# A change to a kernel

A Trainium2 kernel in raw Bass. Each change is traced through the code before it is run; then its result is given, and at the end why.

## The inputs

From the reference program:

~~~python
kernel_name = 'mk_hybrid_d1_jaxref_r8_58bbe9'
~~~

The reference program's inputs, by name, type and shape:

~~~text
L0_attn_a_x: float32 [16, 256, 128]
L0_attn_a_wq: float32 [16, 64, 128]
L0_attn_a_wk: float32 [16, 64, 128]
L0_attn_a_wv: float32 [16, 64, 128]
L0_attn_a_wo: float32 [128, 1024]
L0_attn_b_Wq: float32 [128, 128]
L0_attn_b_Wk: float32 [128, 128]
L0_attn_b_Wv: float32 [128, 128]
L0_attn_b_Wo: float32 [128, 128]
L0_attn_b_bo: float32 [128]
L0_ffn_slot_init: float32 [64, 128]
L0_ffn_w1: float32 [256, 64]
L0_ffn_b1: float32 [64]
L0_ffn_w2: float32 [64, 64]
L0_ffn_b2: float32 [64]
L0_ffn_tau: float32 [1]
L0_ffn_Wih: float32 [384, 128]
L0_ffn_Whh: float32 [384, 128]
L0_ffn_bih: float32 [384]
L0_ffn_bhh: float32 [384]
L0_ffn_wq: float32 [128, 32]
L0_ffn_bq: float32 [32]
L0_ffn_wk: float32 [128, 32]
L0_ffn_bk: float32 [32]
L0_ffn_wv: float32 [128, 128]
L0_ffn_bv: float32 [128]
L0_ffn_ln_g: float32 [128]
L0_ffn_ln_b: float32 [128]
L0_ffn_wvp: float32 [128, 128]
L0_ffn_bvp: float32 [128]
L0_ffn_wo: float32 [128, 128]
L0_ffn_bo: float32 [128]
~~~

## The kernel

This version passes the check below. Parts that the changes do not touch are left out, as marked.

~~~python
import concourse.bass as bass
from concourse import mybir
from contextlib import ExitStack
import numpy as np
F32 = mybir.dt.float32
F16 = mybir.dt.float16
BF16 = mybir.dt.bfloat16
ACT = mybir.ActivationFunctionType
ALU = mybir.AluOpType
X_AXIS = mybir.AxisListType.X
NB, SEQ, D = 16, 256, 128
NT = NB * SEQ // 128
QT = SEQ // 128
H = 16
EA = 64
EB = D // H
GA = H // 4
NS, TOPK, DQ, DH = 64, 8, D // 4, D // 2
EPS = 1e-5
V_UP = 32.0
CHUNKS = 2
CB = NB // CHUNKS
CT = CB * QT
PAIRS = CB // 2
MASKED = -1e30
TAKEN = -3e38
W = EA + 1
ROLLS = H // 2
class Chain:
    def __init__(self, eng, sem):
        self.eng, self.sem, self.count, self.looped = eng, sem, 0, 0
    def link(self, ins):
        self.count += 1
        ins.then_inc(self.sem, 1)
        self.eng.wait_ge(self.sem, self.looped + self.count)
    def enter(self, trip, per):
        self.looped, self.before, self.per = trip * per, self.count, per
    def leave(self, trips):
        assert self.count - self.before == self.per, (self.count - self.before, self.per)
        self.looped, self.count = 0, self.before + trips * self.per
def a_steps(first=False, last=False):
    steps = []
    for g in range(GA):
        prepare = not (last and g == GA - 1)
        begun = not (first and g == 0)
        def put(cond, *new):
            steps.extend((kind, g, n) for kind, n in new if cond)
# ... lines 48 to 69 left out
def b_steps(par, former=True, before=True, ahead=True, ahead2=True):
    one, two = ahead, ahead2
    steps = []
    def put(cond, *names):
        if cond:
            steps.extend((n[0], par, n[1]) if isinstance(n, tuple) else (n, par, 0) for n in names)
    put(True, "soft")
    put(two, "norm")
    put(one, "v", ("roll", 0), ("roll", 1))
    put(before, "yt")
    put(former, ("gather", 1), "normal")
    put(two, "apply")
# ... lines 82 to 85 left out
    put(True, "sumexp")
    put(one, ("roll", 4), ("dots", 0), ("roll", 5))
    put(before, "add")
    put(one, ("roll", 6), ("flip", 0))
    put(two, "xt")
    put(one, ("roll", 7), ("dots", 1))
    put(True, ("gather", 0))
    put(two, "qk")
    put(one, ("flip", 1))
    return steps
A_PROLOGUE = [("norm", 3, 0), ("apply", 3, 0), ("xt", 3, 0), ("qk", 3, 0), ("qk", 3, 1), ("lo", 3, 0),
              ("lo", 3, 1), ("masks", 3, 0), ("max", 3, 0), ("v", 3, 0), ("vlo", 3, 0), ("masks", 3, 1), ("max", 3, 1)]
A_EPILOGUE = [("turn", 0, 0), ("pv", 0, 0), ("pv", 0, 1), ("normal", 0, 0), ("turn", 1, 0), ("project", 1, 0)]
B_PROLOGUE = [("norm", 0, 0), ("apply", 0, 0), ("xt", 0, 0), ("qk", 0, 0), ("v", 1, 0)]
for m in range(ROLLS):
    B_PROLOGUE += [("roll", 1, m)] + ([("dots", 1, m // 4)] if m % 4 == 3 else [])
B_PROLOGUE += [("flip", 1, 0), ("flip", 1, 1), ("norm", 1, 0), ("apply", 1, 0), ("xt", 1, 0), ("qk", 1, 0)]
B_EPILOGUE = [("yt", 0, 0), ("project", 0, 0), ("gather", 0, 1), ("normal", 0, 0), ("ffn_stats", 0, 0), ("add", 0, 0),
              ("ffn_apply", 0, 0), ("yt", 1, 0), ("project", 1, 0), ("add", 1, 0)]
R_STEPS = ("qk", "v", "turn", "project", "xt", "yt")
def fills_of(steps):
    return [s for s in steps if s[0] in R_STEPS]
A_PLAN = [(A_PROLOGUE, -1, None), (a_steps(first=True), 0, None), (a_steps(), 1, NB - 2),
          (a_steps(last=True), NB - 1, None), (A_EPILOGUE, NB, None)]
B_PLAN = [(B_PROLOGUE, -1, None), (b_steps(0, former=False, before=False) + b_steps(1, before=False), 0, None),
# ... lines 111 to 113 left out
F_PLAN = [("stats", 1), ("hidden", 0), ("apply", 1), ("logits", 0), ("hidden", 1),
          ("logits", 1), ("top", 0), ("alpha", 0), ("read", 0), ("top", 1), ("slots", 0), ("inputs", 0), ("alpha", 1),
          ("read", 1), ("gates", 0), ("slots", 1), ("inputs", 1)]
LATER = ["gates", "candidate", "new", "qkv", "scores", "probs", "attend", "ynorm", "values", "out"]
# ... lines 118 to 120 left out
class Fill:
    def __init__(self, number, looped, former):
        self.bank, self.count, self.former = number % 2, number + 1 + looped, former
def run_plan(eng, plan, do, chain=None, per=0):
    number, history = 0, []
    for steps, index, trips in plan:
        mine = fills_of(steps)
        if trips:
            assert len(mine) % 2 == 0 and [f[0] for f in history[-2:]] == mine[-2:]
            with eng.Fori(0, trips) as i:
                if chain:
                    chain.enter(i, per)
                past, k = [(f, index - 1 + i) for f in mine[-2:]], 0
                for step in steps:
                    fill = None
                    if step[0] in R_STEPS:
                        fill = Fill(number + k, i * len(mine), past[-2])
                        past.append((step, index + i))
                        k += 1
                    do(step, index + i, fill)
            if chain:
                chain.leave(trips)
            history += [(f, index + trips - 1) for f in mine]
            number += trips * len(mine)
        else:
            for step in steps:
                fill = None
                if step[0] in R_STEPS:
                    fill = Fill(number, 0, history[-2] if len(history) >= 2 else None)
                    history.append((step, index))
                    number += 1
                do(step, index, fill)
PACK_NAMES = {
# ... lines 154 to 160 left out
def build(nc, x_in, w_in, shapes, scratch, out):
    ctx = ExitStack()
    with ctx:
        def sb(name, shape, dt=F32, stage=ctx):
            return stage.enter_context(nc.sbuf_tensor(name, shape, dt))
        def sem(name):
            return ctx.enter_context(nc.semaphore(name))
# ... lines 168 to 177 left out
                    **dict(zip("ab", shape[1:-1])))
                column += size
        ident, identb = w["ident"], w["identb"]
        ones = sb("ones", [128, 128])
        a_wqk_h, a_wqk_l = sb("a_wqk_h", [128, 8, 2, 128], F16), sb("a_wqk_l", [128, 8, 2, 128], F16)
        a_wv_h, a_wv_l = sb("a_wv_h", [128, H * EA], F16), sb("a_wv_l", [128, H * EA], F16)
        b_w_h, b_w_l = sb("b_w_h", [128, 3, 128], F16), sb("b_w_l", [128, 3, 128], F16)
# ... lines 185 to 192 left out
        X = sb("X", [128, NT, D])
        stats, mv = sb("stats", [128, NT, 6]), sb("mv", [128, NT, 2])
        veps, rstd = sb("veps", [128, NT]), sb("rstd", [128, NT])
        zeros, minus_m, shift = sb("zeros", [128, QT]), sb("minus_m", [128, QT]), sb("shift", [128, QT])
# ... lines 197 to 203 left out
        with ExitStack() as in_f:
# ... lines 205 to 208 left out
            CHUNK_BUFFERS = {
# ... lines 210 to 230 left out
        b_qt = sb("b_qt", [128, 2, SEQ])
        b_kh, b_kl = sb("b_kh", [128, 2, SEQ], F16), sb("b_kl", [128, 2, SEQ], F16)
        b_prod = sb("b_prod", [128, ROLLS, 2, SEQ])
        b_st = sb("b_st", [128, 2, 2 * SEQ])
        b_v = sb("b_v", [128, 2, QT, EB, 2 * H])
        b_e = sb("b_e", [128, 2, QT, H, H])
        b_m, b_rs = sb("b_m", [128, QT, H]), sb("b_rs", [128, 2, QT, H])
        b_w8 = sb("b_w8", [128, QT, H, EB, H])
        b_s = sb("b_s", [128, 2, QT, H * EB])
        b_o = sb("b_o", [128, QT, H, EB])
        b_y, b_yt = sb("b_y", [128, 2, QT, D]), sb("b_yt", [128, SEQ])
        banks = ctx.enter_context(nc.psum_tensor("PS", [128, 8, 512], F32))
        PS = [banks[:, i, :] for i in range(8)]
        R, T, M, O = PS[0:2], PS[2:4], PS[4:6], PS[6:8]
        TT, MM, OO = banks[:, 2:4, :], banks[:, 4:6, :], banks[:, 6:8, :]
# ... lines 246 to 250 left out
        set_mm, set_ev, consts_set = sem("set_mm"), sem("set_ev"), sem("consts_set")
        def mm3(pe, dst, ah, al, bh, bl, start, stop):
            pe.matmul(dst, ah, bh, start=start, stop=False, skip_group_check=True)
            pe.matmul(dst, ah, bl, start=False, stop=False, skip_group_check=True)
            return pe.matmul(dst, al, bh, start=False, stop=stop, skip_group_check=True)
        def wait(eng, semaphore, value):
            if not (isinstance(value, int) and value <= 0):
                eng.wait_ge(semaphore, value)
        def one_tile(t):
            return slice(t, t + 1) if isinstance(t, int) else bass.ds(t, 1)
        def norm_stats(dve, link, X, tile, n, o=0):
            for t in range(n):
                ins = dve.bn_stats(stats[:, o + t, :], X[:, one_tile(tile + t), :].rearrange("p a d -> p (a d)"))
            link(ins)
            dve.memset(gate[:, :], 0.0)
            for t in range(n):
                ins = dve.bn_aggr(mv[:, o + t, :], stats[:, o + t, :])
            return ins
        def norm_rstd(pool, link, n, o=0):
            link(pool.tensor_tensor(veps[:, o:o + n], mv[:, o:o + n, 1], eps[:, 0:n], ALU.add))
            return pool.tensor_tensor(rstd[:, o:o + n], veps[:, o:o + n], minus_half[:, 0:n], ALU.pow)
        def norm_apply(dve, X, tile, n, dst, o=0):
            for t in range(n):
                ins = dve.tensor_scalar(dst[:, t, 0:D], X[:, one_tile(tile + t), :].rearrange("p a d -> p (a d)"),
                                        mv[:, o + t, 0:1], rstd[:, o + t:o + t + 1], ALU.subtract, ALU.mult)
            return ins
# ... lines 277 to 281 left out
        def early_norm(dve, link, kind, rep):
            k = rep * CHUNKS + 1
            if kind == "ffn_stats":
                norm_stats(dve, link, X, 0, CT, CT).then_inc(f["stats"], 1)
            else:
                dve.wait_ge(f["rstd"], k)
                norm_apply(dve, X, 0, CT, f_xs[0], CT).then_inc(f["normed"], 1)
        def early_rstd(pool, link, rep):
            pool.wait_ge(f["stats"], rep * CHUNKS + 1)
            norm_rstd(pool, link, CT, CT).then_inc(f["rstd"], 1)
# ... lines 292 to 298 left out
        def a_read(step, b):
            kind, g, j = step
            u = GA * b + g
            return {"qk": (a_lo, 2 * (u + 1) + j + 1), "v": (a_values, u + 2),
                    "turn": (a_turned, u - 1), "project": (a_added, b), "xt": (a_xl, b + 2)}[kind]
        def half(par):
            return slice(64 * par, 64 * par + 64)
# ... lines 306 to 415 left out
            def do(step, b, fill):
                kind, g, j = step
                u = GA * b + g
                me, nx = g % 2, (g + 1) % 2
                if kind in ("xt", "qk", "v", "turn"):
                    act.wait_ge(a_filled, fill.count)
                    src = R[fill.bank]
                if kind == "xt":
                    act.activation(xh[:, :], src[:, 0:SEQ], ACT.Copy).then_inc(a_xh, 1)
                elif kind == "qk":
                    act.activation(a_qk_h[:, nx, j, :, :].rearrange("p z t -> p (z t)"), src[:, :],
                                   ACT.Copy).then_inc(a_hi, 1)
                elif kind == "v":
                    act.activation(a_vh[:, (g + 1) % GA, :, :, 0:EA], src[:, :].rearrange("p (t h e) -> p t h e", t=QT, h=4),
                                   ACT.Copy).then_inc(a_vhi, 1)
                elif kind == "exps":
                    act.wait_ge(a_exp_mm, 2 * u + j + 1)
                    act.activation((a_p0, a_p1)[j][:, me, :, :, :].rearrange("p a h q -> p a (h q)"),
                                   TT[:, :, 0:512 - 256 * j], ACT.Exp, scale=EA ** -0.5)
                elif kind == "exph":
                    act.activation((a_ph0, a_ph1)[j][:, me, :, :, :].rearrange("p a h q -> p a (h q)"),
                                   TT[:, :, 0:512 - 256 * j], ACT.Exp, scale=EA ** -0.5).then_inc(a_exped, 1)
                elif kind == "turn":
                    c = 2 * ((g - 2) % GA)
                    act.activation(a_ot[:, c:c + 2, :], src[:, :].rearrange("p (c t) -> p c t", c=2),
                                   ACT.Copy).then_inc(a_turned, 1)
            run_plan(act, A_PLAN, do)
        def a_vector(dve, chain):
            link, split = chain.link, {}
            def do(step, b, fill):
                kind, g, j = step
                u = GA * b + g
                me, nx = g % 2, (g + 1) % 2
                if kind in ("ffn_stats", "ffn_apply"):
                    early_norm(dve, link, kind, 0)
                elif kind == "norm":
                    if isinstance(b, int) and b == 0:
                        dve.wait_ge(x_late, 16)
                    norm_stats(dve, link, X, (b + 1) * QT, QT).then_inc(a_stats, 1)
                elif kind == "apply":
                    dve.wait_ge(a_rstd, b + 2)
                    norm_apply(dve, X, (b + 1) * QT, QT, xn).then_inc(a_normed, 1)
                elif kind == "xt":
                    dve.wait_ge(a_xh, b + 2)
                    dve.tensor_tensor(xl[:, :], R[fill.bank][:, 0:SEQ], xh[:, :], ALU.subtract).then_inc(a_xl, 1)
                elif kind == "qk":
                    split[j] = fill.bank
                elif kind == "lo":
                    dve.wait_ge(a_hi, 2 * (u + 1) + j + 1)
                    dve.tensor_tensor(a_qk_l[:, nx, j, :, :].rearrange("p z t -> p (z t)"), R[split[j]][:, :],
                                      a_qk_h[:, nx, j, :, :].rearrange("p z t -> p (z t)"),
                                      ALU.subtract).then_inc(a_lo, 1)
                elif kind == "v":
                    split[2] = fill.bank
                elif kind == "vlo":
                    dve.wait_ge(a_vhi, u + 2)
                    dve.tensor_tensor(a_vl[:, (g + 1) % GA, :, :, :], R[split[2]][:, :].rearrange("p (t h e) -> p t h e", t=QT, h=4),
                                      a_vh[:, (g + 1) % GA, :, :, 0:EA], ALU.subtract).then_inc(a_values, 1)
                elif kind == "max":
                    dve.wait_ge(a_max_mm, 2 * (u + 1) + j + 1)
                    dve.tensor_reduce(a_nm[:, nx, j, :].rearrange("p (a h) -> p a h", a=2)[:, :, 0:2],
                                      MM[:, :, 0:256 * (j + 1)].rearrange("p a (h k) -> p a h k", h=2),
                                      X_AXIS, ALU.max, negate=True).then_inc(a_maxed, 1)
                elif kind == "maxrow":
                    dve.wait_ge(a_row_mm, u + 1)
                    dve.tensor_copy(a_nmt[:, me, :], a_row[:, 0:SEQ]).then_inc(a_maxrow, 1)
                elif kind == "normal":
                    dve.wait_ge(a_pv, 2 * u)
                    o = OO[:, :, 0:4 * W].rearrange("p q (h e) -> p q h e", h=4)
                    link(dve.reciprocal(a_rs[:, :, :], o[:, :, :, EA:EA + 1].rearrange("p q h a -> p q (h a)")))
                    dve.tensor_tensor(a_o[:, nx, :, :, :], o[:, :, :, 0:EA],
                                      a_rs[:, :, :].unsqueeze(3).to_broadcast([128, QT, 4, EA]),
                                      ALU.mult).then_inc(a_normal, 1)
                elif kind == "project":
                    dve.wait_ge(a_filled, fill.count)
                    xb = X[:, bass.ds((b - 1) * QT, QT), :]
                    dve.tensor_tensor(xb, R[fill.bank][:, 0:SEQ].rearrange("p (t d) -> p t d", t=QT), xb,
                                      ALU.add).then_inc(a_added, 1)
            run_plan(dve, A_PLAN, do, chain, 1 + GA)
            dve.wait_ge(a_added, NB)
        def a_gpsimd(pool, chain):
            def do(step, b, fill):
                kind, g, j = step
                u = GA * b + g
                if kind == "ffn_stats":
                    early_rstd(pool, chain.link, 0)
                elif kind == "norm":
                    pool.wait_ge(a_stats, b + 2)
                    norm_rstd(pool, chain.link, QT).then_inc(a_rstd, 1)
                elif kind == "exph":
                    pool.wait_ge(a_exped, 2 * u + j + 1)
                    p, ph, pl = ((a_p0, a_ph0, a_pl0), (a_p1, a_ph1, a_pl1))[j]
                    pool.tensor_tensor(*(n[:, g % 2, :, :, :].rearrange("p a h q -> p (a h q)") for n in (pl, p, ph)),
                                       ALU.subtract).then_inc(a_split, 1)
            run_plan(pool, A_PLAN, do, chain, 1)
        b_filled = sem("b_filled")
        b_stats, b_rstd, b_normed = sem("b_stats"), sem("b_rstd"), sem("b_normed")
        b_xh, b_xl, b_hi, b_lo, b_values = sem("b_xh"), sem("b_xl"), sem("b_hi"), sem("b_lo"), sem("b_values")
        b_rolled, b_multiplied, b_dotted = sem("b_rolled"), sem("b_multiplied"), sem("b_dotted")
        b_shifted, b_exped, b_weighed, b_normal = sem("b_shifted"), sem("b_exped"), sem("b_weighed"), sem("b_normal")
        b_raised, b_flipped = sem("b_raised"), sem("b_flipped")
        b_gathered, b_summed, b_divided = sem("b_gathered"), sem("b_summed"), sem("b_divided")
        b_stored, b_loaded, b_turned, b_added = sem("b_stored"), sem("b_loaded"), sem("b_turned"), sem("b_added")
        def rolled_values(par, t, h0, n):
            v = b_v[:, par, t, 0:1, h0:h0 + 1]
            return bass.AP(v.tensor, v.offset, [list(v.ap[0]), [1, n], [2 * H, EB], [1, H]])
        def rolled_exps(par, t, h0, n):
            x = b_e[:, par, t, h0:h0 + 1, 0:1]
            return bass.AP(x.tensor, x.offset, [list(x.ap[0]), [H, n], [0, EB], [1, H]])
        def b_read(step, i):
            kind, par, j = step
            b = 2 * i + par
            return {"qk": (b_lo, b + 3), "v": (b_values, b + 2), "yt": (b_turned, b - 1), "project": (b_added, b - 1),
                    "xt": (b_xl, b + 3)}[kind]
        def b_tensor(pe):
            def do(step, i, fill):
# ... lines 532 to 534 left out
                if fill:
                    dst = R[fill.bank]
                    if fill.former:
                        wait(pe, *b_read(*fill.former))
                if kind == "xt":
                    pe.wait_ge(b_normed, b + 3)
                    for t in range(QT):
                        ins = pe.transpose(dst[:, t * 128:(t + 1) * 128], xn[:, t, :], ident[:, :])
                    ins.then_inc(b_filled, 1)
                elif kind == "qk":
                    pe.wait_ge(b_xl, b + 3)
                    for z in range(2):
                        ins = mm3(pe, dst[:, z * SEQ:(z + 1) * SEQ], b_w_h[:, z, :], b_w_l[:, z, :],
                                  xh[:, :], xl[:, :], z == 0, z == 1)
                    ins.then_inc(b_filled, 1)
                elif kind == "v":
                    for t in range(QT):
                        tok = slice(t * 128, t * 128 + 128)
                        ins = mm3(pe, dst[:, t * 128:(t + 1) * 128], xh[:, tok], xl[:, tok],
                                  b_w_h[:, 2, :], b_w_l[:, 2, :], t == 0, t == 1)
                    ins.then_inc(b_filled, 1)
                elif kind == "roll":
                    m = ROLLS * (b + 1) + j
                    if j == 0:
                        pe.wait_ge(b_lo, b + 2)
                    wait(pe, b_multiplied, m - 1)
                    for e in range(2):
                        pe.matmul(T[j % 2][:, e * SEQ:(e + 1) * SEQ], w["roll"][:, 2 * j + e, :], b_kh[:, nx, :],
# ... lines 563 to 566 left out
                elif kind == "dots":
                    pe.wait_ge(b_multiplied, ROLLS * (b + 1) + 4 * j + 4)
                    wait(pe, b_raised, 2 * b + j + 1)
                    for n in range(4):
                        ins = pe.matmul(M[j][32 * n:32 * n + 32, :], w["heads"][:, :],
                                        b_prod[:, 4 * j + n, :, :].rearrange("p e t -> p (e t)"), start=True, stop=True)
                    ins.then_inc(b_dotted, 1)
                elif kind == "flip":
                    pe.wait_ge(b_raised, 2 * (b + 1) + j + 1)
                    if j == 0:
                        wait(pe, b_shifted, b)
                    for t in range(QT):
                        for e in range(2):
                            ins = pe.matmul(O[nx][:, t * 256 + 128 * j:t * 256 + 128 * j + 128]
                                            .rearrange("p (n e h) -> p n e h", n=4, e=2)[:, :, e, :],
                                            b_st[:, j, e * SEQ + t * 128:e * SEQ + t * 128 + 128],
                                            ident[:, :].rearrange("p (n h) -> p n h", n=4)[:, :, 0:H],
                                            start=True, stop=True)
                    ins.then_inc(b_flipped, 1)
                elif kind == "yt":
                    pe.wait_ge(b_loaded, 16 * (b - 1))
                    for t in range(QT):
                        ins = pe.transpose(dst[:, t * 128:(t + 1) * 128], b_y[:, par, t, :], ident[:, :])
                    ins.then_inc(b_filled, 1)
                elif kind == "project":
                    pe.wait_ge(b_turned, b - 1)
                    for t in range(QT):
                        out_t = dst[:, t * 128:(t + 1) * 128]
                        pe.matmul(out_t, b_yt[:, t * 128:(t + 1) * 128], w["b_wo"][:, :], start=True, stop=False)
                        ins = pe.matmul(out_t, ones[0:1, :], w["b_bo"][:, :], start=False, stop=True)
                    ins.then_inc(b_filled, 1)
            run_plan(pe, B_PLAN, do)
        def b_scalar(act):
            def do(step, i, fill):
                kind, par, j = step
                b = 2 * i + par
                if kind in ("xt", "qk", "v", "yt"):
                    act.wait_ge(b_filled, fill.count)
                    src = R[fill.bank]
                if kind == "xt":
                    act.activation(xh[:, :], src[:, 0:SEQ], ACT.Copy).then_inc(b_xh, 1)
                elif kind == "qk":
                    act.activation(b_qt[:, par, :], src[:, 0:SEQ], ACT.Copy)
                    act.activation(b_kh[:, par, :], src[:, SEQ:2 * SEQ], ACT.Copy).then_inc(b_hi, 1)
                elif kind == "apply":
                    act.wait_ge(b_rstd, b + 3)
                    for t in range(QT):
                        ins = act.activation(xn[:, t, :], X[:, one_tile((b + 2) * QT + t), :].rearrange("p a d -> p (a d)"),
                                             ACT.Identity, scale=rstd[:, t:t + 1], bias=shift[:, t:t + 1])
                    ins.then_inc(b_normed, 1)
                elif kind == "v":
                    wait(act, b_weighed, 2 * b)
                    for n in range(2):
                        ins = act.activation(b_v[:, 1 - par, :, :, n * H:(n + 1) * H],
                                             src[:, 0:SEQ].rearrange("p (t h e) -> p t e h", t=QT, h=H), ACT.Copy)
                    ins.then_inc(b_values, 1)
                elif kind == "dots":
                    act.wait_ge(b_dotted, 2 * (b + 1) + j + 1)
                    act.activation(b_st[:, j, :], M[j][:, :], ACT.Copy).then_inc(b_raised, 1)
                elif kind == "soft":
                    act.wait_ge(b_shifted, b + 1)
                    act.activation(b_e[:, par, :, :, :], b_e[:, par, :, :, :], ACT.Exp, scale=EB ** -0.5).then_inc(b_exped, 1)
                elif kind == "yt":
                    act.activation(b_yt[:, :], src[:, 0:SEQ], ACT.Copy).then_inc(b_turned, 1)
            run_plan(act, B_PLAN, do)
        def b_vector(dve, chain):
            link, bank = chain.link, [None]
            def do(step, i, fill):
                kind, par, j = step
                b = 2 * i + par
                if kind in ("ffn_stats", "ffn_apply"):
                    early_norm(dve, link, kind, 1)
                elif kind == "norm":
                    norm_stats(dve, link, X, (b + 2) * QT, QT).then_inc(b_stats, 1)
                elif kind == "xt":
                    dve.wait_ge(b_xh, b + 3)
                    dve.tensor_tensor(xl[:, :], R[fill.bank][:, 0:SEQ], xh[:, :], ALU.subtract).then_inc(b_xl, 1)
                elif kind == "qk":
                    dve.wait_ge(b_hi, b + 3)
                    dve.tensor_tensor(b_kl[:, par, :], R[fill.bank][:, SEQ:2 * SEQ], b_kh[:, par, :],
                                      ALU.subtract).then_inc(b_lo, 1)
                elif kind == "roll":
                    dve.wait_ge(b_rolled, ROLLS * (b + 1) + j + 1)
                    if j % 4 == 0:
                        wait(dve, b_dotted, 2 * b + j // 4 + 1)
                    dve.tensor_tensor(b_prod[:, j, :, :], T[j % 2][:, :].rearrange("p (e t) -> p e t", e=2),
                                      b_qt[:, 1 - par, :].unsqueeze(1).to_broadcast([128, 2, SEQ]),
                                      ALU.mult).then_inc(b_multiplied, 1)
                elif kind == "soft":
                    dve.wait_ge(b_flipped, 2 * (b + 1))
                    sc = O[par][:, :].rearrange("p (t s h) -> p t h s", t=QT, s=H)
                    link(dve.tensor_reduce(b_m[:, :, :], sc, X_AXIS, ALU.max))
                    dve.tensor_tensor(b_e[:, par, :, :, :], sc, b_m[:, :, :].unsqueeze(3).to_broadcast([128, QT, H, H]),
                                      ALU.subtract).then_inc(b_shifted, 1)
                elif kind == "sumexp":
                    dve.wait_ge(b_exped, b + 1)
                    link(dve.tensor_reduce(b_rs[:, par, :, :], b_e[:, par, :, :, :],
                                           X_AXIS, ALU.add))
                    dve.reciprocal(b_rs[:, par, :, :].rearrange("p t h -> p (t h)"),
                                   b_rs[:, par, :, :].rearrange("p t h -> p (t h)")).then_inc(b_divided, 1)
                elif kind == "gather":
                    dve.wait_ge(b_weighed, 2 * b if j else 2 * b + 1)
                    ins = dve.tensor_reduce(b_s[:, par ^ j, j, :], b_w8[:, j, :, :, :].rearrange("p h e s -> p (h e) s"),
                                            X_AXIS, ALU.add)
                    ins.then_inc((b_gathered, b_summed)[j], 1)
                elif kind == "project":
                    bank[0] = R[fill.bank], fill.count
                elif kind == "add":
                    projected, count = bank[0]
                    dve.wait_ge(b_filled, count)
                    xb = X[:, bass.ds((b - 2) * QT, QT), :]
                    ins = dve.tensor_tensor(xb, projected[:, 0:SEQ].rearrange("p (t d) -> p t d", t=QT), xb, ALU.add)
                    ins.then_inc(b_added, 1)
            run_plan(dve, B_PLAN, do, chain, 2 * 3)
            dve.wait_ge(b_added, NB)
        def b_gpsimd(pool, chain):
            def do(step, i, fill):
                kind, par, j = step
                b = 2 * i + par
                if kind == "ffn_stats":
                    early_rstd(pool, chain.link, 1)
                elif kind == "norm":
                    pool.wait_ge(b_stats, b + 3)
                    pool.tensor_tensor(minus_m[:, :], zeros[:, :], mv[:, 0:QT, 0], ALU.subtract)
                    chain.link(norm_rstd(pool, chain.link, QT))
                    pool.tensor_tensor(shift[:, :], minus_m[:, :], rstd[:, 0:QT], ALU.mult).then_inc(b_rstd, 1)
                elif kind == "normal":
                    pool.wait_ge(b_summed, b)
                    pool.wait_ge(b_divided, b)
                    wait(pool, b_stored, 32 * (b - 1))
                    pool.tensor_tensor(b_o[:, :, :, :].rearrange("p t h e -> p (t h) e"),
                                       b_s[:, 1 - par, :, :].rearrange("p t (h e) -> p (t h) e", e=EB),
                                       b_rs[:, 1 - par, :, :].rearrange("p t h -> p (t h)").unsqueeze(2)
                                       .to_broadcast([128, QT * H, EB]), ALU.mult).then_inc(b_normal, 1)
                elif kind == "weigh":
                    if j == 0:
                        pool.wait_ge(b_exped, b + 1)
                        pool.wait_ge(b_values, b + 1)
                        wait(pool, b_gathered, b)
                    else:
                        wait(pool, b_summed, b)
                    pool.tensor_tensor(b_w8[:, j, :, :, :], rolled_values(par, j, 0, H), rolled_exps(par, j, 0, H),
                                       ALU.mult).then_inc(b_weighed, 1)
            run_plan(pool, B_PLAN, do, chain, 2 * 2)
        GROUPS = CT // 4
        def f_order(t):
            b, q = divmod(t, QT)
            return (b // 2) * 4 + q * 2 + b % 2
        def f_plan(do, rep):
            for kind, c in F_PLAN:
                do(kind, c, c + rep * CHUNKS + 1)
        def f_banks(c):
            return PS[4 * c:4 * c + 4], (PS[6:8], PS[4:6])[c]
        def f_tensor(pe, rep):
            def do(kind, c, k):
                v = chunk[c]
                B, L = f_banks(c)
# ... lines 724 to 817 left out
            def router(pe, c, k, n):
                pe.wait_ge(f["xt_ev"], (k - 1) * GROUPS + n + 1)
                wait(pe, f["gelu"], (k - 1) * GROUPS + n - 1 if (c or n >= 2) else 0)
                pe.matmul(PS[2 + n % 2][0:DH, :], w["w1a"][:, :], f_xt[:, n * 512:(n + 1) * 512],
                          start=True, stop=True).then_inc(f["h_mm"], 1)
            f_plan(do, rep)
        def f_scalar(act, rep):
            def do(kind, c, k):
                v = chunk[c]
                B = f_banks(c)[0]
                if kind == "hidden":
                    for n in range(GROUPS + 1):
                        if n < GROUPS:
                            act.wait_ge(f["xt_mm"], (k - 1) * GROUPS + n + 1)
                            act.activation(f_xt[:, n * 512:(n + 1) * 512], PS[n % 2][:, :], ACT.Copy).then_inc(f["xt_ev"], 1)
                        if n == 0 and c:
                            act.wait_ge(f["logit_mm"], k - 1)
                        if n >= 1:
                            act.wait_ge(f["h_mm"], (k - 1) * GROUPS + n)
                            act.activation(f_h[0:DH, (n - 1) * 512:n * 512], PS[2 + (n - 1) % 2][0:DH, :], ACT.Gelu,
                                           bias=c1[:, :]).then_inc(f["gelu"], 1)
                elif kind == "alpha":
                    act.wait_ge(f["shifted"], k)
                    act.activation(f_e[:, :, :], f_e[:, :, :], ACT.Exp).then_inc(f["logit_exp"], 1)
                elif kind == "read":
                    act.wait_ge(f["alt_mm"], k)
                    for n in range(2):
                        ins = act.activation(v["alt"][:, 4 * n:4 * n + 4, :].rearrange("p a s -> p (a s)"), B[2 + n][:, :],
                                             ACT.Copy)
                    ins.then_inc(f["alt_ev"], 1)
                elif kind == "inputs":
                    act.wait_ge(f["sit_mm"], k)
                    act.activation(v["sit"][:, :], B[0][:, :], ACT.Copy).then_inc(f["sit"], 1)
                elif kind == "gates":
                    act.wait_ge(f["gates"], k)
                    act.activation(v["r"][:, :], v["r"][:, :], ACT.Tanh, scale=0.5)
                    act.activation(v["zg"][:, :], v["zg"][:, :], ACT.Tanh, scale=0.5).then_inc(f["gates_tanh"], 1)
                elif kind == "candidate":
                    act.wait_ge(f["n_in"], k)
                    act.activation(v["n"][:, :], v["n"][:, :], ACT.Tanh, bias=w["bih"][:, 2:3]).then_inc(f["n_tanh"], 1)
                elif kind == "qkv":
                    act.wait_ge(f["qk_mm"], k)
                    act.activation(v["q"][:, :], B[0][0:DQ, :], ACT.Identity, bias=w["bqk"][0:DQ, :]).then_inc(f["q"], 1)
                elif kind == "scores":
                    act.wait_ge(f["score"], k)
                    act.activation(v["s"][:, :, :], v["s"][:, :, :], ACT.Exp, scale=DQ ** -0.5).then_inc(f["score_exp"], 1)
                elif kind == "probs":
                    act.wait_ge(f["pt_mm"], k)
                    act.activation(v["pt"][:, :], B[0][:, :], ACT.Copy).then_inc(f["pt"], 1)
                elif kind == "ynorm":
                    act.wait_ge(f["yt_mm"], k)
                    act.activation(v["yt"][:, :], B[2][:, :], ACT.Copy).then_inc(f["yt"], 1)
            f_plan(do, rep)
        def f_vector(dve, rep, chain):
            link = chain.link
            def pairs(ap):
                return ap.rearrange("p (a d) -> p a d", a=PAIRS)
            def slots(ap):
                return ap.rearrange("p (b s) -> p b s", s=NS)
            def do(kind, c, k):
                v = chunk[c]
                B, L = f_banks(c)
# ... lines 880 to 978 left out
                elif kind == "out":
                    for n in range(4):
# ... lines 981 to 984 left out
                        dve.tensor_tensor(xs, B[n][:, :].rearrange("p (a e) -> p a e", a=2), xs,
                                          ALU.add).then_inc(f["added"], 1)
            f_plan(do, rep)
            dve.wait_ge(f["added"], (rep + 1) * CHUNKS * 4)
        def f_gpsimd(pool, rep, chain):
            def do(kind, c, k):
                if kind == "stats":
                    pool.wait_ge(f["stats"], k)
                    norm_rstd(pool, chain.link, CT).then_inc(f["rstd"], 1)
                elif kind == "attend":
                    pool.wait_ge(f["ystats"], k)
                    norm_rstd(pool, chain.link, PAIRS, c * CT).then_inc(f["yrstd"], 1)
            f_plan(do, rep)
        def set_tensor(pe):
# ... lines 999 to 1008 left out
            pe.matmul(PS[5][:, 0:128], cmid_rows[:, :], w["wo"], start=True, stop=False)
            pe.matmul(PS[5][:, 0:128], ones[0:1, :], w["bo"], start=False, stop=True).then_inc(set_mm, 1)
            pe.wait_ge(consts_set, 1)
        def set_vector(dve, link):
# ... lines 1013 to 1020 left out
            dve.tensor_copy(bv_rows[:, :], PS[3][:, 0:128])
            dve.tensor_scalar(wcomb[:, :], PS[7][:, 0:128], w["ln_g"], None, ALU.mult).then_inc(set_ev, 1)
            link(dve.scalar_tensor_tensor(inv_tau[:, 0:1], w["tau"], -1.0, w["tau"], ALU.mult, ALU.max))
            link(dve.tensor_scalar(inv_tau[:, 0:1], inv_tau[:, 0:1], 0.1, None, ALU.add))
            link(dve.reciprocal(inv_tau[:, 1:2], inv_tau[:, 0:1]))
            dve.tensor_scalar(w2s[:, :], w["w2b"], inv_tau[:, 1:2], None, ALU.mult)
            link(dve.tensor_copy(b_w_h[:, :, :], w["b_wqkv"]))
            dve.tensor_tensor(b_w_l[:, :, :], w["b_wqkv"], b_w_h[:, :, :], ALU.subtract)
            dve.wait_ge(set_mm, 2)
            dve.tensor_tensor(c1[:, :], PS[4][0:DH, 0:1], w["b1"], ALU.add)
            dve.tensor_copy(crow[:, :], PS[5][:, 0:128]).then_inc(consts_set, 1)
        block = ctx.enter_context(nc.Block())
        @block.sync
        def _(sp):
            early = 2 * QT
            sp.dma_start(X[:, 0:early, :], x_in[:, 0:early, :]).then_inc(x_early, 16)
            for n in ("first", "masks"):
                sp.dma_start(packs[n][:, :], w_in[n]).then_inc(a_loaded, 16)
            sp.dma_start(X[:, early:NT, :], x_in[:, early:NT, :]).then_inc(x_late, 16)
            for n in ("rest", "rolls"):
                sp.dma_start(packs[n][:, :], w_in[n]).then_inc(w_loaded, 16)
            for b in range(NB):
                slot = scratch[b % 2]
                sp.wait_ge(b_normal, b + 1)
                if b >= 2:
                    sp.wait_ge(b_loaded, 16 * (b - 1))
# ... lines 1047 to 1050 left out
                if b >= 2:
                    sp.wait_ge(b_turned, b - 1)
                sp.dma_start(b_y[:, b % 2, :, :], slot.rearrange("(t g) s e -> t (g s e)", t=QT)
                             .rearrange("t (p d) -> p t d", d=D)).then_inc(b_loaded, 16)
# ... lines 1055 to 1077 left out
        def _(act):
            act.wait_ge(dve_set, 1)
            a_scalar(act)
            act.wait_ge(consts_set, 1)
            f_scalar(act, 0)
            b_scalar(act)
            f_scalar(act, 1)
# ... lines 1085 to 1103 left out
        def _(pe):
            pe.wait_ge(pool_set, 1)
            pe.wait_ge(dve_set, 1)
            a_tensor(pe)
            set_tensor(pe)
            f_tensor(pe, 0)
            b_tensor(pe)
            f_tensor(pe, 1)
# ... lines 1112 to 1115 left out
    roll = np.zeros((128, H, 128), np.float16)
# ... lines 1117 to 1129 left out
def kernel(**inputs):
    import concourse.bacc as bacc
    from concourse.bass_utils import run_bass_kernel_spmd
    def get(name):
        return np.asarray(inputs[name])
    def ffn(name):
        return get("L0_ffn_" + name)
    def column(v):
        return v.reshape(-1, 1)
    def flat_t(v):
        return v.reshape(H * EA, D).T
# ... lines 1141 to 1165 left out
    x_in = nc.dram_tensor("x_dram", list(x.shape), F32, kind="ExternalInput").ap()
    w_in = {}
    for pack, names in PACK_NAMES.items():
# ... lines 1169 to 1175 left out
        w_in[pack] = nc.dram_tensor(pack + "_dram", list(a.shape), mybir.dt.from_np(a.dtype), kind="ExternalInput").ap()
    out = nc.dram_tensor("out_dram", list(x.shape), F32, kind="ExternalOutput").ap()
    scratch = nc.dram_tensor("scratch_dram", [2, H, SEQ, EB], F32, kind="Internal").ap()
# ... lines 1179 to 1182 left out
~~~

## The check

Each version is built for the chip and then run in the instruction-level simulator with its race detector on. The run must end, and the outputs must be finite and agree with the reference within bounds. A version can fail by a data race, a semaphore race, a deadlock, NaN or inf, wrong values, a read of memory that it has not written, or a refusal by the build. The simulator fills memory that was never written with NaN and refuses most reads of bytes that still belong to an earlier tile.

## Change 1, to the kernel above

~~~diff
--- before.py
+++ after.py
@@ -73,9 +73,11 @@
     def put(cond, *names):
         if cond:
             steps.extend((n[0], par, n[1]) if isinstance(n, tuple) else (n, par, 0) for n in names)
+    put(one, "v", "early")
     put(True, "soft")
     put(two, "norm")
-    put(one, "v", ("roll", 0), ("roll", 1))
+    put(True, "shift")
+    put(one, ("roll", 0), ("roll", 1))
     put(before, "yt")
     put(former, ("gather", 1), "normal")
     put(two, "apply")
@@ -86,9 +88,9 @@
     put(True, "sumexp")
     put(one, ("roll", 4), ("dots", 0), ("roll", 5))
     put(before, "add")
-    put(one, ("roll", 6), ("flip", 0))
+    put(one, ("roll", 6), ("flip", 0), ("roll", 7))
     put(two, "xt")
-    put(one, ("roll", 7), ("dots", 1))
+    put(one, ("dots", 1))
     put(True, ("gather", 0))
     put(two, "qk")
     put(one, ("flip", 1))
@@ -96,7 +98,7 @@
 A_PROLOGUE = [("norm", 3, 0), ("apply", 3, 0), ("xt", 3, 0), ("qk", 3, 0), ("qk", 3, 1), ("lo", 3, 0),
               ("lo", 3, 1), ("masks", 3, 0), ("max", 3, 0), ("v", 3, 0), ("vlo", 3, 0), ("masks", 3, 1), ("max", 3, 1)]
 A_EPILOGUE = [("turn", 0, 0), ("pv", 0, 0), ("pv", 0, 1), ("normal", 0, 0), ("turn", 1, 0), ("project", 1, 0)]
-B_PROLOGUE = [("norm", 0, 0), ("apply", 0, 0), ("xt", 0, 0), ("qk", 0, 0), ("v", 1, 0)]
+B_PROLOGUE = [("norm", 0, 0), ("apply", 0, 0), ("xt", 0, 0), ("qk", 0, 0), ("v", 1, 0), ("early", 1, 0)]
 for m in range(ROLLS):
     B_PROLOGUE += [("roll", 1, m)] + ([("dots", 1, m // 4)] if m % 4 == 3 else [])
 B_PROLOGUE += [("flip", 1, 0), ("flip", 1, 1), ("norm", 1, 0), ("apply", 1, 0), ("xt", 1, 0), ("qk", 1, 0)]
@@ -234,7 +236,8 @@
         b_st = sb("b_st", [128, 2, 2 * SEQ])
         b_v = sb("b_v", [128, 2, QT, EB, 2 * H])
         b_e = sb("b_e", [128, 2, QT, H, H])
-        b_m, b_rs = sb("b_m", [128, QT, H]), sb("b_rs", [128, 2, QT, H])
+        b_nm, b_rs = sb("b_nm", [128, QT, H], BF16), sb("b_rs", [128, 2, QT, H])
+        b_bo_h, b_bo_l, ones_h = sb("b_bo_h", [1, D], F16), sb("b_bo_l", [1, D], F16), sb("ones_h", [1, 128], F16)
         b_w8 = sb("b_w8", [128, QT, H, EB, H])
         b_s = sb("b_s", [128, 2, QT, H * EB])
         b_o = sb("b_o", [128, QT, H, EB])
@@ -510,9 +513,10 @@
             run_plan(pool, A_PLAN, do, chain, 1)
         b_filled = sem("b_filled")
         b_stats, b_rstd, b_normed = sem("b_stats"), sem("b_rstd"), sem("b_normed")
+        b_q = sem("b_q")
         b_xh, b_xl, b_hi, b_lo, b_values = sem("b_xh"), sem("b_xl"), sem("b_hi"), sem("b_lo"), sem("b_values")
         b_rolled, b_multiplied, b_dotted = sem("b_rolled"), sem("b_multiplied"), sem("b_dotted")
-        b_shifted, b_exped, b_weighed, b_normal = sem("b_shifted"), sem("b_exped"), sem("b_weighed"), sem("b_normal")
+        b_maxed, b_shifted, b_exped, b_weighed, b_normal = sem("b_maxed"), sem("b_shifted"), sem("b_exped"), sem("b_weighed"), sem("b_normal")
         b_raised, b_flipped = sem("b_raised"), sem("b_flipped")
         b_gathered, b_summed, b_divided = sem("b_gathered"), sem("b_summed"), sem("b_divided")
         b_stored, b_loaded, b_turned, b_added = sem("b_stored"), sem("b_loaded"), sem("b_turned"), sem("b_added")
@@ -525,7 +529,7 @@
         def b_read(step, i):
             kind, par, j = step
             b = 2 * i + par
-            return {"qk": (b_lo, b + 3), "v": (b_values, b + 2), "yt": (b_turned, b - 1), "project": (b_added, b - 1),
+            return {"qk": (b_q, b + 3), "v": (b_values, b + 2), "yt": (b_turned, b - 1), "project": (b_added, b - 1),
                     "xt": (b_xl, b + 3)}[kind]
         def b_tensor(pe):
             def do(step, i, fill):
@@ -553,7 +557,12 @@
                         ins = mm3(pe, dst[:, t * 128:(t + 1) * 128], xh[:, tok], xl[:, tok],
                                   b_w_h[:, 2, :], b_w_l[:, 2, :], t == 0, t == 1)
                     ins.then_inc(b_filled, 1)
-                elif kind == "roll":
+                elif kind == "shift":
+                    pe.wait_ge(b_maxed, b + 1)
+                    pe.matmul(O[par][:, :].rearrange("p (t s h) -> p t s h", t=QT, s=H), identb[:, :],
+                              b_nm[:, :, :].unsqueeze(2).to_broadcast([128, QT, H, H]), start=False, stop=True,
+                              skip_group_check=True).then_inc(b_shifted, 1)
+                elif kind == "early" or kind == "roll" and j > 0:
                     m = ROLLS * (b + 1) + j
                     if j == 0:
                         pe.wait_ge(b_lo, b + 2)
@@ -574,14 +583,14 @@
                 elif kind == "flip":
                     pe.wait_ge(b_raised, 2 * (b + 1) + j + 1)
                     if j == 0:
-                        wait(pe, b_shifted, b)
+                        wait(pe, b_exped, b)
                     for t in range(QT):
                         for e in range(2):
                             ins = pe.matmul(O[nx][:, t * 256 + 128 * j:t * 256 + 128 * j + 128]
                                             .rearrange("p (n e h) -> p n e h", n=4, e=2)[:, :, e, :],
                                             b_st[:, j, e * SEQ + t * 128:e * SEQ + t * 128 + 128],
                                             ident[:, :].rearrange("p (n h) -> p n h", n=4)[:, :, 0:H],
-                                            start=True, stop=True)
+                                            start=j == 0 and t == 0 and e == 0, stop=False, skip_group_check=True)
                     ins.then_inc(b_flipped, 1)
                 elif kind == "yt":
                     pe.wait_ge(b_loaded, 16 * (b - 1))
@@ -590,13 +599,22 @@
                     ins.then_inc(b_filled, 1)
                 elif kind == "project":
                     pe.wait_ge(b_turned, b - 1)
+                    for bo in (b_bo_h, b_bo_l):
+                        pe.matmul(dst[:, 0:SEQ].rearrange("p (t d) -> p t d", t=QT), ones_h[:, :],
+                                  bo[:, :].unsqueeze(1).to_broadcast([1, QT, D]), start=bo is b_bo_h, stop=False,
+                                  skip_group_check=True)
                     for t in range(QT):
                         out_t = dst[:, t * 128:(t + 1) * 128]
-                        pe.matmul(out_t, b_yt[:, t * 128:(t + 1) * 128], w["b_wo"][:, :], start=True, stop=False)
-                        ins = pe.matmul(out_t, ones[0:1, :], w["b_bo"][:, :], start=False, stop=True)
+                        pe.matmul(out_t, ident[:, :], X[:, one_tile((b - 2) * QT + t), :].rearrange("p a d -> p (a d)"),
+                                  start=False, stop=False, skip_group_check=True)
+                    for t in range(QT):
+                        out_t = dst[:, t * 128:(t + 1) * 128]
+                        ins = pe.matmul(out_t, b_yt[:, t * 128:(t + 1) * 128], w["b_wo"][:, :], start=False,
+                                        stop=t == QT - 1, skip_group_check=True)
                     ins.then_inc(b_filled, 1)
             run_plan(pe, B_PLAN, do)
         def b_scalar(act):
+            bank = [None]
             def do(step, i, fill):
                 kind, par, j = step
                 b = 2 * i + par
@@ -606,8 +624,8 @@
                 if kind == "xt":
                     act.activation(xh[:, :], src[:, 0:SEQ], ACT.Copy).then_inc(b_xh, 1)
                 elif kind == "qk":
-                    act.activation(b_qt[:, par, :], src[:, 0:SEQ], ACT.Copy)
                     act.activation(b_kh[:, par, :], src[:, SEQ:2 * SEQ], ACT.Copy).then_inc(b_hi, 1)
+                    act.activation(b_qt[:, par, :], src[:, 0:SEQ], ACT.Copy).then_inc(b_q, 1)
                 elif kind == "apply":
                     act.wait_ge(b_rstd, b + 3)
                     for t in range(QT):
@@ -623,18 +641,28 @@
                 elif kind == "dots":
                     act.wait_ge(b_dotted, 2 * (b + 1) + j + 1)
                     act.activation(b_st[:, j, :], M[j][:, :], ACT.Copy).then_inc(b_raised, 1)
-                elif kind == "soft":
+                elif kind == "shift":
                     act.wait_ge(b_shifted, b + 1)
-                    act.activation(b_e[:, par, :, :, :], b_e[:, par, :, :, :], ACT.Exp, scale=EB ** -0.5).then_inc(b_exped, 1)
+                    act.activation(b_e[:, par, :, :, :], O[par][:, :].rearrange("p (t s h) -> p t h s", t=QT, s=H),
+                                   ACT.Exp, scale=EB ** -0.5).then_inc(b_exped, 1)
+                elif kind == "project":
+                    bank[0] = R[fill.bank], fill.count
+                elif kind == "add":
+                    projected, count = bank[0]
+                    act.wait_ge(b_filled, count)
+                    act.activation(X[:, bass.ds((b - 2) * QT, QT), :], projected[:, 0:SEQ]
+                                   .rearrange("p (t d) -> p t d", t=QT), ACT.Copy).then_inc(b_added, 1)
                 elif kind == "yt":
                     act.activation(b_yt[:, :], src[:, 0:SEQ], ACT.Copy).then_inc(b_turned, 1)
             run_plan(act, B_PLAN, do)
         def b_vector(dve, chain):
-            link, bank = chain.link, [None]
+            link = chain.link
             def do(step, i, fill):
                 kind, par, j = step
                 b = 2 * i + par
                 if kind in ("ffn_stats", "ffn_apply"):
+                    if kind == "ffn_stats":
+                        dve.wait_ge(b_added, NB // 2)
                     early_norm(dve, link, kind, 1)
                 elif kind == "norm":
                     norm_stats(dve, link, X, (b + 2) * QT, QT).then_inc(b_stats, 1)
@@ -647,6 +675,8 @@
                                       ALU.subtract).then_inc(b_lo, 1)
                 elif kind == "roll":
                     dve.wait_ge(b_rolled, ROLLS * (b + 1) + j + 1)
+                    if j == 0:
+                        dve.wait_ge(b_q, b + 2)
                     if j % 4 == 0:
                         wait(dve, b_dotted, 2 * b + j // 4 + 1)
                     dve.tensor_tensor(b_prod[:, j, :, :], T[j % 2][:, :].rearrange("p (e t) -> p e t", e=2),
@@ -655,9 +685,7 @@
                 elif kind == "soft":
                     dve.wait_ge(b_flipped, 2 * (b + 1))
                     sc = O[par][:, :].rearrange("p (t s h) -> p t h s", t=QT, s=H)
-                    link(dve.tensor_reduce(b_m[:, :, :], sc, X_AXIS, ALU.max))
-                    dve.tensor_tensor(b_e[:, par, :, :, :], sc, b_m[:, :, :].unsqueeze(3).to_broadcast([128, QT, H, H]),
-                                      ALU.subtract).then_inc(b_shifted, 1)
+                    dve.tensor_reduce(b_nm[:, :, :], sc, X_AXIS, ALU.max, negate=True).then_inc(b_maxed, 1)
                 elif kind == "sumexp":
                     dve.wait_ge(b_exped, b + 1)
                     link(dve.tensor_reduce(b_rs[:, par, :, :], b_e[:, par, :, :, :],
@@ -669,15 +697,7 @@
                     ins = dve.tensor_reduce(b_s[:, par ^ j, j, :], b_w8[:, j, :, :, :].rearrange("p h e s -> p (h e) s"),
                                             X_AXIS, ALU.add)
                     ins.then_inc((b_gathered, b_summed)[j], 1)
-                elif kind == "project":
-                    bank[0] = R[fill.bank], fill.count
-                elif kind == "add":
-                    projected, count = bank[0]
-                    dve.wait_ge(b_filled, count)
-                    xb = X[:, bass.ds((b - 2) * QT, QT), :]
-                    ins = dve.tensor_tensor(xb, projected[:, 0:SEQ].rearrange("p (t d) -> p t d", t=QT), xb, ALU.add)
-                    ins.then_inc(b_added, 1)
-            run_plan(dve, B_PLAN, do, chain, 2 * 3)
+            run_plan(dve, B_PLAN, do, chain, 2 * 2)
             dve.wait_ge(b_added, NB)
         def b_gpsimd(pool, chain):
             def do(step, i, fill):
@@ -1024,7 +1044,10 @@
             link(dve.tensor_scalar(inv_tau[:, 0:1], inv_tau[:, 0:1], 0.1, None, ALU.add))
             link(dve.reciprocal(inv_tau[:, 1:2], inv_tau[:, 0:1]))
             dve.tensor_scalar(w2s[:, :], w["w2b"], inv_tau[:, 1:2], None, ALU.mult)
+            dve.memset(ones_h[:, :], 1.0)
+            dve.tensor_copy(b_bo_h[:, :], w["b_bo"])
             link(dve.tensor_copy(b_w_h[:, :, :], w["b_wqkv"]))
+            dve.tensor_tensor(b_bo_l[:, :], w["b_bo"], b_bo_h[:, :], ALU.subtract)
             dve.tensor_tensor(b_w_l[:, :, :], w["b_wqkv"], b_w_h[:, :, :], ALU.subtract)
             dve.wait_ge(set_mm, 2)
             dve.tensor_tensor(c1[:, :], PS[4][0:DH, 0:1], w["b1"], ALU.add)
~~~

### Trace

1. Hunks in diff order:
 - `b_steps`: `v` and the new `early` go before `soft`; new `shift`; `roll 7` before `xt`.
 - `B_PROLOGUE`: `early` after `v`.
 - Buffers: `b_m` becomes bf16 `b_nm`; new fp16 `b_bo_h`, `b_bo_l`, `ones_h` (under 1 KiB).
 - Semaphores: `b_q`, `b_maxed`.
 - `b_read`: `qk` is released by `b_q`.
 - PE: `shift` into O[par]; roll 0 under `early`; flip waits `b_exped` and has one start; `project` adds bias and X in PSUM.
 - ACT: `b_kh` before `b_qt`; Exp from O; `add` writes X.
 - DVE: `soft` is a reduce only; `add` removed; new waits on `b_q` and `b_added`; 2*3 becomes 2*2.
 - `set_vector`: fills the fp16 constants.
 - Left out in part: `b_steps` lines 82-85, `b_tensor` 532-534 and 563-566, `f_tensor`, `set_vector` 1013-1020.

2. Fill order. `early` and `shift` are not in `R_STEPS`, and `v` was already the first fill of a step. Banks and counts keep their sequence. On PE, ("roll",0) matches no branch; `early` (j=0) does that work once. DVE has no `early` branch and multiplies at ("roll",0). The `b_rolled` counts therefore agree.

3. Does `b_q` release an R bank while DVE still reads it for `b_kl`? The second fill after `qk` reuses the bank. With `before`, the sequence is qk(b-1), v(b), yt(b); PE runs `early` in between with `pe.wait_ge(b_lo, b + 2)`, exactly the count of qk(b-1). At b=0 the fill is `xt`, again after `early` (b_lo >= 2). In the prologue, `early` waits b_lo >= 1 before xt1 reuses qk0's bank. At b=14 it waits 16, covering the last qk from b=13. The DVE read is always ordered.

4. T banks. At `early`, m = 8(b+1), and PE waits `b_multiplied` >= m-1, so roll m-2, the last user of T[0], has been read. `b_qt` is now written after `b_hi`; DVE's new `dve.wait_ge(b_q, b + 2)` at j == 0 covers the qk of step b-1. `dots 1` still waits eight products, and DVE issues roll 7 before `xt`, so there is no cycle.

5. O accumulation. Flip starts only at j=0, t=0, e=0. The Trainium skill's PSUM page says a first matmul clears bits over the whole bank in the written quadrants; M=128 writes all four. The other seven matmuls cover disjoint columns and overwrite. The shift then finds all 512 bits set and adds. O[nx] and O[par] are separate banks, so the other bank's start does not interfere. `b_nm` as [t, s broadcast, h] matches the `(t s h)` columns. Rounding the maximum to bf16 only changes the common shift, which cancels against the sum.

6. Order around O: DVE reduces, `b_maxed`, PE adds, `b_shifted`, ACT reads, `b_exped`. Flip at step b refills O[nx], last read by Exp at b-1, and waits `b_exped` >= b. `b_nm` is rewritten only after `b_flipped` 2(b+2), issued behind that step's shift on PE, whose matmuls complete in order.

7. `b_e[par]` is now written only by ACT. Its readers at b-2 are Pool `weigh` and DVE `sumexp`. ACT's `v` at step b waits `b_weighed` 2b; at b=15, with no `v`, the b=14 wait of 28 covers steps through 13. `sumexp` precedes DVE `soft` of step b, which feeds the shift. Covered.

8. Does moving `v` ahead of `soft` block? ACT `v`(b) needs Pool's weigh of b-1, which needs `b_exped` b, `b_values` b, `b_gathered` b-1 and `b_summed` b-1; all come from step b-1 or earlier work. PE shift(b) needs `soft`(b), which needs only flips of step b-1. No loop.

9. `project`: the first fp16 bias matmul starts over `dst[:, 0:SEQ]`; the low bias, X and `b_yt` products then accumulate. X tiles (b-2) are read by PE and overwritten by ACT only after `b_filled`. X from phase F was completed by DVE before `b_stats`, and PE inherits that through `b_rstd` and `b_normed`. ACT sets `bank[0]` at `project` and uses it at the same step's `add`. qk's former, `project`, waits `b_added` b-1, the same count as before.

10. X readers afterwards. `ffn_stats` reads tiles 0-15, batches 0-7; `b_added` >= 8 suffices. It sits in the epilogue after 14 adds for b=2..15, so it is reachable. DVE ends with `b_added` >= NB. PE's guard into `f_tensor(pe, 1)` is in left-out lines and is not judged.

11. Constants. `b_bo_h` is copied before the linked `b_w_h` copy, so the later wait covers it by VectorE's strict FIFO. `b_bo_l` and `ones_h` precede `consts_set`, which PE waits for. The chain per step falls to `norm_stats` and `sumexp`: 2 per parity, 4 per trip, matching 2*2.

12. Operand legality: bf16 `b_nm` against `identb`, fp16 against fp16, and fp32 `ident` against fp32 X are consistent pairs. N is 512 for the shift and 256 for the bias, each within one bank. Zero-step moving dimensions lie in the free axis. The X slice uses the same `one_tile` form as ACT.

13. Bank sharing. ACT now raises `b_hi` after `b_kh` and then reads `src[:, 0:SEQ]`, while DVE may read `R[fill.bank][:, SEQ:2 * SEQ]`. Nothing orders these two reads, and previously `b_hi` followed both ACT reads. The PSUM page says ScalarE and VectorE reads of one bank and quadrant collide on silicon. For the simulator, the two are reads of disjoint bytes; neither changes data, so no byte race results. Whether its detector also flags paired reads is not settled by the page. This remains the one open exposure.

14. Weighing. Counts, releases, accumulation bits and residual ordering all close. The riskiest new access is the early bank release through `b_q`, closed by `pe.wait_ge(b_lo, b + 2)` in `early`. The read-read bank overlap of step 13 is a real hardware hazard and the main way the forecast could fail, as a bank conflict. Values and byte ordering otherwise hold, so a pass is more likely than not.

Verdict before the run: it passes the check (chance of passing: 66 in 100).

### Result

The version failed with a data race.

~~~text
PsumBankConflict: PSUM bank conflict (core 0): DVE READ(PS) and the earlier Activation READ(PS) both use PSUM bank 1, partitions 0-31, and nothing orders them: the earlier instruction is Activation instruction #571 and engine DVE is only synchronized with Activation instructions through #570.
Prior Instruction I-788 : ACT Activation out=[dt.float32@b_qt_set:[[512, 128], [1, 256]]] in=[dt.float32@PS_set+512:[[4096, 128], [1, 256]], 0, 1, 0] func=ActivationFunctionType.Copy  update:S[b_q]++1
Current Instruction I-1773 : DVE TensorTensor wait:S[b_hi]>=1 out=[dt.float16@b_kl_set:[[512, 128], [1, 256]]] in=[dt.float32@PS_set+768:[[4096, 128], [1, 256]], dt.float16@b_kh_set:[[512, 128], [1, 256]]] op=AluOpType.subtract  update:S[b_lo]++1
~~~

## Trying a fix

Step 13 found it: the earlier read, #571 (I-788), is the `b_qt` copy raising `b_q`; DVE's I-1773 waits only for `b_hi`, hence through #570. A repair must order DVE's `b_kl` read after `b_q`, keeping `b_kh` first and the R release.

~~~diff
--- before.py
+++ after.py
@@ -672,4 +672,5 @@
                 elif kind == "qk":
                     dve.wait_ge(b_hi, b + 3)
+                    dve.wait_ge(b_q, b + 3)
                     dve.tensor_tensor(b_kl[:, par, :], R[fill.bank][:, SEQ:2 * SEQ], b_kh[:, par, :],
                                       ALU.subtract).then_inc(b_lo, 1)
~~~

The `b_qt` copy of this fill is number b + 3 on `b_q`, so DVE reads the bank only after both ACT copies. Those copies need nothing further from DVE, so no cycle appears, and no chain count or space changes. `early` still waits for `b_lo` before PE refills the bank. What remains is a fault hidden behind this one: O accumulation, X written by ACT, or the left-out guard into `f_tensor`. Chance of passing: 80 in 100.

The patched version read memory that it had not written, or went out of bounds.

~~~text
RuntimeError: Attempt to read data for sbuf tensor ones_h (id: 118) accessed memory that's potentially conflicting with
  - f_n0 (line 167, 
~~~

### A second try, on top of the first

The bank conflict is gone; another fault that it hid now shows. The message, cut after its first entry, says that a read of `ones_h` meets memory conflicting with `f_n0`. The printed order explains it: `ones_h`, `b_bo_h` and `b_bo_l` are declared among the B buffers, below the `in_f` block, so they likely share bytes with the chunk buffers. Yet `set_vector` fills them, and PE runs `set_tensor`, `f_tensor(pe, 0)`, then `b_tensor`: phase F overwrites the constants before `project` reads them. `b_w_h`, filled beside them, is declared above that block. Change 1 added both the declarations and the early fills. All three constants need their fill after the first F phase. Filling in `b_vector` takes no space; moving the declarations up would lengthen the region that phase F shares.

~~~diff
--- before.py
+++ after.py
@@ -699,4 +699,7 @@
                                             X_AXIS, ALU.add)
                     ins.then_inc((b_gathered, b_summed)[j], 1)
+            dve.memset(ones_h[:, :], 1.0)
+            link(dve.tensor_copy(b_bo_h[:, :], w["b_bo"]))
+            dve.tensor_tensor(b_bo_l[:, :], w["b_bo"], b_bo_h[:, :], ALU.subtract)
             run_plan(dve, B_PLAN, do, chain, 2 * 2)
             dve.wait_ge(b_added, NB)
@@ -1046,8 +1049,5 @@
             link(dve.reciprocal(inv_tau[:, 1:2], inv_tau[:, 0:1]))
             dve.tensor_scalar(w2s[:, :], w["w2b"], inv_tau[:, 1:2], None, ALU.mult)
-            dve.memset(ones_h[:, :], 1.0)
-            dve.tensor_copy(b_bo_h[:, :], w["b_bo"])
             link(dve.tensor_copy(b_w_h[:, :, :], w["b_wqkv"]))
-            dve.tensor_tensor(b_bo_l[:, :], w["b_bo"], b_bo_h[:, :], ALU.subtract)
             dve.tensor_tensor(b_w_l[:, :, :], w["b_wqkv"], b_w_h[:, :, :], ALU.subtract)
             dve.wait_ge(set_mm, 2)
~~~

DVE ends phase F with a wait on `f["added"]`, so the fills follow the use of the shared bytes. PE waits for `b_maxed`, raised later on DVE, before any `project`, which orders its reads after the fills. The added link stands before the plan, so the four links per trip still count. The remaining risk is the layout shift of the buffers declared after the constants, and the left-out guard into the last phase. Chance of passing: 72 in 100.

The patched version passed the check.

The run confirms the two repairs together; no run tested the `ones_h` hunk alone, and the patched version was not run on a chip. Both faults are cured. Given up are the `b_kl` subtraction beside the `b_qt` read, and the bias fills in `set_vector`. "All three constants need their fill after the first F phase" holds only below `in_f`; declared above, an early fill survives. The message reports the sharing for `ones_h` and `f_n0`; for `b_bo_h` and `b_bo_l` it is inferred from the printed order, since the lines that declare the chunk buffers are left out. Moving the declarations up would not lengthen the shared bytes; it would add to what stays allocated through phase F. The first try's "A repair must order DVE's `b_kl` read after `b_q`" is too strict: a wait for `b_lo` before the `b_qt` copy would order the two reads the other way.

## Why change 1 failed

The rule that decides the first fault is on the Trainium skill's PSUM page: ScalarE and VectorE may not use one bank and quadrant at once, reads included, even at disjoint columns. Before the change `b_hi` was raised by the second of the two activations, so it covered both reads.

The second fault has its own rule: a value written early must lie in bytes that no later phase reuses before its last read, or be written after that reuse. Before the change `project` took its bias operands from `ones`, declared above `in_f`, and from the loaded pack.

A chip would be exposed to the first fault too: the page measured ScalarE-read with VectorE-read raising `PSUM_COLLISION` on every execute, mostly with wrong data. This kernel on a chip: not run.

The trace in hindsight. Step 13 reached the very pair of reads and wrote "Nothing orders these two reads", then discounted it with "reads of disjoint bytes; neither changes data, so no byte race results". It left open whether the detector flags paired reads, although the PSUM page counts reads against reads at disjoint columns of one bank. Step 14 did call the overlap the main way to fail, yet forecast a pass. Its "Values and byte ordering otherwise hold" was false, as was step 13's "This remains the one open exposure": the bytes of `ones_h` are reused before `project` reads them. Step 14 also named the early bank release through `b_q` as the riskiest new access, which is not what failed.

Step 11 missed the second fault. It checked that the fills of `ones_h` and `b_bo_l` come before `consts_set`, not whether their bytes survive phase F until `project`; step 1 counted only their size.

Step 3 asked only whether `b_q` frees the bank too early for `b_kl`; its ordering claims are not contradicted, and the patched version still relies on `early` waiting for `b_lo`. Step 9 says `bank[0]` is used "at the same step's `add`", which holds for `B_EPILOGUE` as printed; for the loop the `project` line is left out, so the claim is unsupported there.

To carry over. When a semaphore increment moves to an earlier one of two PSUM accesses on one engine, check whether the engine it releases then touches the same bank and 32-partition quadrant while the other access is still open; disjoint columns and read-only access give no protection. When a constant is filled phases ahead of its use, check that its bytes are not lent to a buffer in between.
